# A change to a kernel

A Trainium2 kernel in raw Bass. Each change is traced through the code before it is run; then its result is given, and at the end why.

## The inputs

From the reference program:

~~~python
kernel_name = 'mk_lm_tower_d1_tok_ids768_r4_e2d473'
~~~

The reference program's inputs, by name, type and shape:

~~~text
x: int32 [16, 256]
L0_tok_emb: float32 [8000, 192]
L0_tok_Wq: float32 [192, 768]
L0_tok_bq: float32 [768]
L0_tok_Wk: float32 [192, 768]
L0_tok_bk: float32 [768]
L0_tok_Wv: float32 [192, 768]
L0_tok_bv: float32 [768]
L0_tok_Wo: float32 [768, 192]
L0_tok_bo: float32 [192]
L0_tok_W1: float32 [192, 768]
L0_tok_b1: float32 [768]
L0_tok_W2: float32 [768, 192]
L0_tok_b2: float32 [192]
L0_tok_ln1_w: float32 [256, 192]
L0_tok_ln1_b: float32 [256, 192]
L0_tok_ln2_w: float32 [256, 192]
L0_tok_ln2_b: float32 [256, 192]
L0_attn_Wq: float32 [192, 192]
L0_attn_bq: float32 [192]
L0_attn_Wk: float32 [192, 192]
L0_attn_bk: float32 [192]
L0_attn_Wv: float32 [192, 192]
L0_attn_bv: float32 [192]
L0_attn_Wpk: float32 [192, 192]
L0_attn_bpk: float32 [192]
L0_attn_Wpv: float32 [192, 192]
L0_attn_bpv: float32 [192]
L0_ffn_ln1_g: float32 [192]
L0_ffn_ln1_b: float32 [192]
L0_ffn_qkv_w: float32 [192, 576]
L0_ffn_qkv_b: float32 [576]
L0_ffn_proj_w: float32 [192, 192]
L0_ffn_proj_b: float32 [192]
L0_ffn_ln2_g: float32 [192]
L0_ffn_ln2_b: float32 [192]
L0_ffn_gate_w: float32 [192, 8]
L0_ffn_w1: float32 [8, 192, 768]
L0_ffn_b1: float32 [8, 768]
L0_ffn_w2: float32 [8, 768, 192]
L0_ffn_b2: float32 [8, 192]
~~~

## The kernel

This version passes the check below. Parts that the changes do not touch are left out, as marked.

~~~python
import concourse.bass as bass
from concourse import mybir
from contextlib import ExitStack
P = 128
B, S, D, H = 16, 256, 192, 768
V = 8000
C = 96
CK = (C, C + 1)
NT = S // P
HC = H // P
HEADS, HD = 12, 16
NJ = 3
NE = 8
CHUNK = 32
SLOTS = (0, 1)
ROUNDS = B // len(SLOTS)
STEP = 256
REG = B * S + STEP
MAX_STEPS = 2 * B * S // STEP + NE
MASKED = -1.0e30
TAKEN = -3.0e38
TAKEN_BELOW = -1.0e38
LN_EPS = 1e-5
CONSTS = {"ident": 128, "ones": 128, "mean": 128, "before": 128, "pos": 384, "mask": 384, "seq": 384,
          "phrase": 256, "real": 2, "expert": 8, "region": 8, "row": 1, "power": 4}
PE_STEPS = ["yT", "q1", "v1", "s1", "p1T", "a1", "stat1", "y1T", "f", "stat2",
            "hT", "ph", "q2", "q3", "v2", "pv", "phr", "s2", "wT", "sum",
            "xT", "qk0", "qk1", "qk2", "v3",
            "S0", "m0", "St0", "o0", "S1", "m1", "St1", "o1", "S2", "m2", "St2", "o2",
            "proj", "x2T", "logit", "rank"]
ACT_STEPS = ["yT", "v1", "p1", "y1T", "gelu", "hT", "v2", "pv", "e2", "wT",
             "xT", "qk1", "v3", "P0", "P1", "P2", "x2T", "eg"]
POOL_STEPS = ["idx", "r1", "r2", "r3", "r4", "r5", "base"]
DVE_STEPS = ["y", "q1", "max1", "p1T", "rr", "R1", "bs1", "mv1", "sq1", "st1", "nv1", "ve1", "z1", "y1",
             "R2", "bs2", "mv2", "sq2", "st2", "nv2", "ve2", "z2", "y2",
             "bs3", "mv3", "ve3", "h", "ph", "q2", "prod", "sc", "t1", "nm", "mr1", "t2", "mr2", "sel", "w",
             "den", "rden", "real", "u", "hn", "bs4", "mv4", "ve4", "x3", "qk0", "qk2",
             "max_0", "qm_0", "sh_0", "rc_0", "on_0", "max_1", "qm_1", "sh_1", "rc_1", "on_1",
             "max_2", "qm_2", "sh_2", "rc_2", "on_2",
             "xx", "bs5", "mv5", "ve5", "x2", "lg", "top", "ix", "ixf", "oh", "cnt", "dg",
             "pos", "run", "pick", "slotf", "slot", "slots", "g1a", "g1", "g2"]
EARLY = ["y", "yT", "q1", "s1", "p1T", "a1", "stat1", "y1", "y1T", "f", "stat2", "y2", "h", "h_ph", "q2", "s2",
         "w", "sum", "x3"]
LATE = ["xT", "qk", "S0", "m0", "St0", "o0", "S1", "m1", "St1", "o1", "S2", "m2", "St2", "o2",
        "proj", "x2", "x2T", "logit", "rank"]
TURNS = [x for pair in zip(LATE, EARLY) for x in pair]
class At:
    def __init__(self, names):
        self.names, self.next = names, {s: 0 for s in SLOTS}
    def step(self, s, name):
        assert self.names[self.next[s] % len(self.names)] == name, (name, self.names[self.next[s] % len(self.names)])
        self.next[s] += 1
        return 1
    def after(self, n, name):
        return n * len(self.names) + (self.names.index(name) + 1)
def block_kernel(nc, A, out):
    f32, i32, u32 = mybir.dt.float32, mybir.dt.int32, mybir.dt.uint32
    ACT = mybir.ActivationFunctionType
    ALU = mybir.AluOpType
    AX = mybir.AxisListType
    ctx = ExitStack()
    with ctx:
        def sb(name, shape, dt=f32):
            return ctx.enter_context(nc.sbuf_tensor(name, shape, dt))
        def two(name, shape, dt=f32):
            return [sb(f"{name}_{s}", shape, dt) for s in SLOTS]
        def sem(name):
            return ctx.enter_context(nc.semaphore(name))
        const = sb("const", [P, sum(CONSTS.values())])
        K, at = {}, 0
# ... lines 71 to 85 left out
        m_qk1, m_qk2, m_qpk = (sb(f"m_{x}", [C + 1, 2, D + 1]) for x in ("qk1", "qk2", "qpk"))
# ... lines 87 to 89 left out
        w_v3 = sb("w_v3", [C + 1, 2, D])
# ... lines 91 to 96 left out
        place = sb("place", [P, B, 2 * NT])
        place_t, place_s = sb("place_t", [P, B * 2 * NT]), sb("place_s", [P, B * 2 * NT])
        slot_of = sb("slot_of", [P, B, 2 * NT], u32)
        running = sb("running", [P, NE])
        emb = two("emb", [P, NT, D])
        idx = two("idx", [P, NT], i32)
        y, z, y2, h, hn, x3, x2, g_f = (two(x, [P, NT * D]) for x in ("y", "z", "y2", "h", "hn", "x3", "x2", "g_f"))
        xT = two("xT", [C + 1, 2, S])
        phT = two("phT", [C + 1, 2, S])
        qT = two("qT", [C + 1, 2, S])
        pr = two("pr", [C + 1, 2, S])
        vv, pv = two("vv", [P, NT, D]), two("pv", [P, NT, D])
        pP, pT = two("pP", [P, NT, S]), two("pT", [P, NT, S])
        sc, sr = two("sc", [P, 384]), two("sr", [P, 384])
        qk = two("qk", [P, NJ, 2, S])
        vx = two("vx", [P, NT, HEADS, 32])
        prob = two("prob", [P, 4, NT, S])
        mb = two("mb", [P, NT, P])
        sh = two("sh", [P, S])
        on = two("on", [P, NJ, S])
        sm = two("sm", [P, 96])
        top = two("top", [P, 2 * NT, 8])
        ix = two("ix", [P, NT, 8], u32)
# ... lines 120 to 125 left out
        ps = [ctx.enter_context(nc.psum_tensor(f"ps{s}", [P, 4, 512], f32)) for s in SLOTS]
        dram_x = nc.dram_tensor("expert_rows", [NE * REG, D], f32, kind="Internal").ap()
        dram_y = nc.dram_tensor("expert_results", [MAX_STEPS * STEP, D], f32, kind="Internal").ap()
        zeros = sb("zeros", [P, D])
        pad = sb("pad", [P, 2 * NE], u32)
        table = sb("table", [P, 4 * NE])
        steps_of = sb("steps_of", [P, 2 * NE], i32)
        ex, eT, eh, ey = h[0], xT[0], prob[0], y[0]
        eh = prob[0][:].rearrange("p i t n -> p (i t) n")
        back = [prob[1][:].rearrange("p i t n -> p (i t n)")[:, s * 4 * D:(s + 1) * 4 * D].rearrange("p (k d) -> p k d", d=D)
                for s in SLOTS]
        final = z
        def small(s, at, n=1):
            return sm[s][:, at:at + n]
        loaded = sem("weights_loaded")
        consts_loaded = sem("consts_loaded")
# ... lines 142 to 145 left out
        pe_done = [sem(f"pe_done_{s}") for s in SLOTS]
        act_done = [sem(f"act_done_{s}") for s in SLOTS]
# ... lines 148 to 150 left out
        scattered = [sem(f"scattered_{s}") for s in SLOTS]
        stored = sem("stored")
        dve_passed, pool_passed, pe_passed = sem("dve_passed"), sem("pool_passed"), sem("pe_passed")
# ... lines 154 to 164 left out
        final_free = [sem(f"final_free_{s}") for s in SLOTS]
        def each_step(eng, body, first=None):
            eng.wait_ge(ranked, 1)
            with eng.Fori(0, NE // 2) as pair:
                for par in range(2):
                    e = pair * 2 + par
                    count = eng.value_load(steps_of[0:1, bass.ds(e, 1)], min_val=1, max_val=B * S // STEP)
                    before = eng.value_load(steps_of[0:1, bass.ds(e + NE, 1)], min_val=0, max_val=MAX_STEPS - 1)
                    if first is not None:
                        first(par, e, before)
                    with eng.Fori(0, count) as t:
                        body(par, e, t, before + t)
        def total_steps(eng):
            return (eng.value_load(steps_of[0:1, NE - 1:NE], min_val=1, max_val=B * S // STEP)
                    + eng.value_load(steps_of[0:1, 2 * NE - 1:2 * NE], min_val=0, max_val=MAX_STEPS - 1))
        def staggered(eng, chain, now):
            running_chain, stage = {}, {}
            def half(late, early, n_late, n_early):
                if late is not None:
                    now[late] = n_late
                if early is not None:
                    now[early] = n_early
                    running_chain[early] = chain(early)
                    stage[early] = next(running_chain[early])
                for name in TURNS:
                    s = late if name in LATE else early
                    if s is not None and stage[s] == name:
                        stage[s] = next(running_chain[s], None)
            half(None, 0, None, 0)
            with eng.Fori(0, ROUNDS - 1) as n:
                half(0, 1, n, n)
                half(1, 0, n, n + 1)
            half(0, 1, ROUNDS - 1, ROUNDS - 1)
            half(1, None, ROUNDS - 1, None)
        pe_at, act_at, dve_at, pool_at = At(PE_STEPS), At(ACT_STEPS), At(DVE_STEPS), At(POOL_STEPS)
# ... lines 200 to 225 left out
            def load_rows(par, e, t, g):
                sp.wait_ge(x_turned, g + 1)
                sp.dma_start(ex[:].rearrange("p (t d) -> p t d", d=D),
                             dram_x[bass.ds(e * REG + t * STEP, STEP), :].rearrange("(t p) d -> p t d", p=P)).then_inc(x_loaded, 16)
# ... lines 230 to 246 left out
        def products(lhsT, rhs, n_chunks, width):
            for half in range(2):
                for k in range(n_chunks):
                    last = nc.tensor.matmul(ps[0][0:C + 1, half, 0:width],
                                            lhsT[:, k, half * C:half * C + C + 1], rhs[:, k, 0:width],
                                            start=(k == 0), stop=(k == n_chunks - 1))
            return last
# ... lines 254 to 256 left out
        def _(pe):
# ... lines 258 to 267 left out
            def transposes(s, src, bank):
                v = src[s][:].rearrange("p (t d) -> p t d", d=D)
                for c in range(2):
                    for t in range(NT):
                        last = nc.tensor.transpose(ps[s][0:C, bank, c * S + t * P:c * S + (t + 1) * P],
                                                   v[:, t, c * C:(c + 1) * C], ident)
                return last
            def project_T(s, w, act, bank):
                for m in range(2):
                    for c in range(2):
                        last = nc.tensor.matmul(ps[s][0:C + 1, bank, m * S:(m + 1) * S],
                                                w[0:CK[c], c, m * C:m * C + C + 1], act[s][0:CK[c], c, :],
                                                start=(c == 0), stop=(c == 1))
                return last
            def project(s, w, act, bank, rows=CK, width=D):
                for t in range(NT):
                    for c in range(2):
                        last = nc.tensor.matmul(ps[s][:, bank, t * width:(t + 1) * width],
                                                act[s][0:rows[c], c, t * P:(t + 1) * P], w[0:rows[c], c, :],
                                                start=(c == 0), stop=(c == 1))
                return last
            now = {}
            def dve(s, name):
                pe.wait_ge(dve_done[s], dve_at.after(now[s], name))
            def act(s, name):
                pe.wait_ge(act_done[s], act_at.after(now[s], name))
            def chain(s):
# ... lines 295 to 324 left out
                nc.tensor.matmul(ps[s][:, 2, 0:2], K["mean"], small(s, 8, 2), start=True,
                                 stop=True).then_inc(pe_done[s], pe_at.step(s, "stat1"))
                yield "y1T"
                dve(s, "y1")
                transposes(s, y, 0).then_inc(pe_done[s], pe_at.step(s, "y1T"))
                yield "f"
                act(s, "y1T")
                project(s, m_ff, xT, 3).then_inc(pe_done[s], pe_at.step(s, "f"))
                yield "stat2"
                dve(s, "sq2")
                nc.tensor.matmul(ps[s][:, 2, 0:2], K["mean"], small(s, 8, 2), start=True,
                                 stop=True).then_inc(pe_done[s], pe_at.step(s, "stat2"))
                yield "h"
                dve(s, "h")
# ... lines 339 to 346 left out
                act(s, "hT")
                project_T(s, m_qk2, xT, 2).then_inc(pe_done[s], pe_at.step(s, "q2"))
                project_T(s, m_qpk, xT, 3).then_inc(pe_done[s], pe_at.step(s, "q3"))
                project(s, w_v2, xT, 0).then_inc(pe_done[s], pe_at.step(s, "v2"))
                dve(s, "ph")
                project(s, w_pv, phT, 1).then_inc(pe_done[s], pe_at.step(s, "pv"))
                yield "s2"
                dve(s, "prod")
# ... lines 355 to 375 left out
                last.then_inc(pe_done[s], pe_at.step(s, "sum"))
                yield "xT"
                dve(s, "x3")
                transposes(s, h, 0).then_inc(pe_done[s], pe_at.step(s, "xT"))
                yield "qk"
                act(s, "xT")
                for j in range(NJ):
                    for r in range(2):
                        for c in range(2):
                            last = nc.tensor.matmul(ps[s][:, 1 + j, r * S:(r + 1) * S],
                                                    w_qk[0:CK[c], c, (2 * j + r) * P:(2 * j + r + 1) * P],
                                                    xT[s][0:CK[c], c, :], start=(c == 0), stop=(c == 1))
                    last.then_inc(pe_done[s], pe_at.step(s, f"qk{j}"))
                project(s, w_v3, xT, 0).then_inc(pe_done[s], pe_at.step(s, "v3"))
                for j in range(NJ):
                    yield f"S{j}"
                    if j == 0:
                        dve(s, "qk2")
                        act(s, "v3")
                    else:
                        dve(s, f"on_{j - 1}")
                    for t in range(NT):
                        for i in range(4):
                            q = slice(32 * i, 32 * i + 32)
                            last = nc.tensor.matmul(ps[s][:, i, t * S:(t + 1) * S], qk[s][q, j, 0, t * P:(t + 1) * P],
                                                    qk[s][q, j, 1, :], start=True, stop=True)
                    last.then_inc(pe_done[s], pe_at.step(s, f"S{j}"))
                    yield f"m{j}"
                    dve(s, f"max_{j}")
                    for t in range(NT):
                        last = nc.tensor.transpose(ps[s][:, 0, t * P:(t + 1) * P], mb[s][:, t, :], ident)
                    last.then_inc(pe_done[s], pe_at.step(s, f"m{j}"))
                    yield f"St{j}"
                    dve(s, f"qm_{j}")
                    for t in range(NT):
                        for i in range(4):
                            q = slice(32 * i, 32 * i + 32)
                            last = nc.tensor.matmul(ps[s][:, i, t * S:(t + 1) * S], qk[s][q, j, 1, t * P:(t + 1) * P],
                                                    qk[s][q, j, 0, :], start=True, stop=True)
                    last.then_inc(pe_done[s], pe_at.step(s, f"St{j}"))
                    yield f"o{j}"
                    act(s, f"P{j}")
                    for t in range(NT):
                        for i in range(4):
                            last = nc.tensor.matmul(ps[s][32 * i:32 * i + 32, 0, 0:S], vx[s][:, t, 4 * j + i, :],
                                                    prob[s][:, i, t, :], start=(t == 0), stop=(t == NT - 1))
                    last.then_inc(pe_done[s], pe_at.step(s, f"o{j}"))
                yield "proj"
                dve(s, "on_2")
                for t in range(NT):
                    for j in range(NJ):
                        last = nc.tensor.matmul(ps[s][:, 1, t * D:(t + 1) * D], on[s][:, j, t * P:(t + 1) * P],
# ... lines 428 to 430 left out
                dve(s, "x2")
                transposes(s, x2, 0).then_inc(pe_done[s], pe_at.step(s, "x2T"))
                yield "logit"
                act(s, "x2T")
                project(s, w_gate, xT, 2, rows=(C, C), width=NE).then_inc(pe_done[s], pe_at.step(s, "logit"))
                yield "rank"
                dve(s, "cnt")
                r = ps[s][:, 3, 0:3 * NE]
                nc.tensor.matmul(r[:, 0:NE], K["before"], cnt[s][:, 0, :], start=True, stop=True)
                nc.tensor.matmul(r[:, NE:2 * NE], K["before"], cnt[s][:, 1, :], start=True, stop=False)
                nc.tensor.matmul(r[:, NE:2 * NE], K["ones"], cnt[s][:, 0, :], start=False, stop=True)
                nc.tensor.matmul(r[:, 2 * NE:3 * NE], K["ones"], cnt[s][:, 0, :], start=True, stop=False)
                nc.tensor.matmul(r[:, 2 * NE:3 * NE], K["ones"], cnt[s][:, 1, :], start=False,
                                 stop=True).then_inc(pe_done[s], pe_at.step(s, "rank"))
            staggered(pe, chain, now)
            pe.sem_inc(x_turned, 1)
            rows = ex[:].rearrange("p (t d) -> p t d", d=D)
            def turn():
                for c in range(2):
                    for t in range(NT):
                        last = nc.tensor.transpose(ps[1][0:C, 2, c * S + t * P:c * S + (t + 1) * P],
                                                   rows[:, t, c * C:(c + 1) * C], ident)
                last.then_inc(x_turned, 1)
            pe.wait_ge(x_loaded, 16)
            turn()
            def weights(par, e, g):
                pe.wait_ge(e_loaded, e * 64 + 64)
                pe.sem_inc(pe_passed, 1)
            def step(par, e, t, g):
                def up(k):
                    w = e_w1[par][0:C, :].rearrange("p (c n) -> p c n", c=2)
                    for c in range(2):
                        last = nc.tensor.matmul(ps[0][:, k % 4, 0:STEP], w[:, c, k * P:(k + 1) * P], eT[0:C, c, :],
                                                start=(c == 0), stop=(c == 1))
                    last.then_inc(h_psum, 1)
                def down(k):
                    pe.wait_ge(h_ready, g * HC + (k + 1))
                    w = e_w2[par].rearrange("p (c n) -> p c n", c=HC)
                    for t_ in range(NT):
                        last = nc.tensor.matmul(ps[1][:, t_, 0:D], eh[:, k, t_ * P:(t_ + 1) * P], w[:, k, :],
                                                start=(k == 0), stop=(k == HC - 1))
                    return last
                pe.wait_ge(xT_ready, g + 1)
                up(0)
                for k in range(1, HC):
                    up(k)
                    if k == 1:
                        pe.wait_ge(y_ready, g + 1)
                    down(k - 1)
                pe.wait_ge(x_loaded, g * 16 + 32)
                turn()
                down(HC - 1).then_inc(y_psum, 1)
            each_step(pe, step, weights)
        @block.scalar
        def _(act):
            act.wait_ge(loaded, n_loaded)
            now = {}
            def pe(s, name):
                act.wait_ge(pe_done[s], pe_at.after(now[s], name))
            def dve(s, name):
                act.wait_ge(dve_done[s], dve_at.after(now[s], name))
            def copy_T(s, name):
                pe(s, name)
                nc.scalar.copy(xT[s][0:C, :, :], ps[s][0:C, 0, :]).then_inc(act_done[s], act_at.step(s, name))
            def affine_T(s, name, which):
                pe(s, name)
                for c in range(2):
                    last = nc.scalar.activation(xT[s][0:C, c, :], ps[s][0:C, 0, c * S:(c + 1) * S], ACT.Identity,
                                                bias=affine[:, c, which + 1:which + 2], scale=affine[:, c, which:which + 1])
                last.then_inc(act_done[s], act_at.step(s, name))
            def chain(s):
                yield "yT"
                copy_T(s, "yT")
                yield "q1"
                pe(s, "v1")
                nc.scalar.copy(vv[s][:], ps[s][:, 2, 0:NT * D]).then_inc(act_done[s], act_at.step(s, "v1"))
                yield "s1"
                dve(s, "max1")
                for t in range(NT):
                    last = nc.scalar.activation(pP[s][:, t, :], ps[s][:, 3, t * S:(t + 1) * S], ACT.Exp,
                                                bias=small(s, t), accum_out=small(s, 2 + t))
                last.then_inc(act_done[s], act_at.step(s, "p1"))
                yield "y1T"
                copy_T(s, "y1T")
                yield "f"
                pe(s, "f")
                nc.scalar.activation(g_f[s][:], ps[s][:, 3, 0:NT * D], ACT.Gelu).then_inc(
                    act_done[s], act_at.step(s, "gelu"))
                yield "h"
                copy_T(s, "hT")
                yield "q2"
                pe(s, "v2")
                nc.scalar.copy(vv[s][:], ps[s][:, 0, 0:NT * D]).then_inc(act_done[s], act_at.step(s, "v2"))
                pe(s, "pv")
                nc.scalar.copy(pv[s][:], ps[s][:, 1, 0:NT * D]).then_inc(act_done[s], act_at.step(s, "pv"))
                yield "s2"
                dve(s, "nm")
# ... lines 528 to 532 left out
                yield "w"
                pe(s, "wT")
                nc.scalar.copy(sr[s][:], ps[s][:, 3, 0:3 * P]).then_inc(act_done[s], act_at.step(s, "wT"))
                yield "xT"
                affine_T(s, "xT", 0)
                yield "qk"
                pe(s, "qk1")
                nc.scalar.copy(qk[s][:, 1, :, :], ps[s][:, 2, :]).then_inc(act_done[s], act_at.step(s, "qk1"))
                pe(s, "v3")
                nc.scalar.copy(vx[s][:, :, :, 0:HD],
                               ps[s][:, 0, 0:NT * D].rearrange("p (t h d) -> p t h d", t=NT, h=HEADS)).then_inc(
                    act_done[s], act_at.step(s, "v3"))
                for j in range(NJ):
                    yield f"St{j}"
                    pe(s, f"St{j}")
                    nc.scalar.activation(prob[s][:].rearrange("p i t n -> p (i t n)"),
                                         ps[s][:].rearrange("p i n -> p (i n)"), ACT.Exp, scale=HD ** -0.5).then_inc(
                        act_done[s], act_at.step(s, f"P{j}"))
                yield "x2T"
                affine_T(s, "x2T", 2)
                yield "logit"
                dve(s, "dg")
# ... lines 555 to 557 left out
            def weights(par, e, g):
                act.wait_ge(e_loaded, e * 64 + 64)
            def step(par, e, t, g):
                for k in range(HC):
                    act.wait_ge(h_psum, g * HC + (k + 1))
                    nc.scalar.activation(eh[:, k, :], ps[0][:, k % 4, 0:STEP], ACT.Gelu,
                                         bias=e_b1[par][:, k:k + 1]).then_inc(h_ready, 1)
            each_step(act, step, weights)
        @block.gpsimd
        def _(pool):
# ... lines 568 to 571 left out
            last.then_inc(pool_preset, 1)
            pool.wait_ge(consts_loaded, 32)
            def gather(s):
                for t in range(NT):
                    nc.gpsimd.indirect_dma_start(
                        out=emb[s][:, t, :], out_offset=None, in_=A["emb"],
                        in_offset=bass.IndirectOffsetOnAxis(ap=idx[s][:, t:t + 1].bitcast(u32), axis=0)).then_inc(gathered[s], 16)
            def load_expert(e, par):
                for dst, name in ((e_w1[par][0:C, :], "e_w1"), (e_w2[par], "e_w2"), (e_b1[par], "e_b1"), (e_b2[par], "e_b2")):
                    nc.gpsimd.dma_start(dst, A[name][bass.ds(e, 1), :, :].rearrange("e p n -> p (e n)")).then_inc(e_loaded, 16)
            pool.wait_ge(fold_cp, len(folds))
            for s in SLOTS:
                nc.gpsimd.tensor_copy(idx[s][:], ids[:, s * NT:(s + 1) * NT]).then_inc(pool_preset, 1)
                pool.wait_ge(pool_preset, 2 + s)
                gather(s)
            load_expert(0, 0)
            now = {}
            def dve(s, name):
                pool.wait_ge(dve_done[s], dve_at.after(now[s], name))
            def rsqrt(s, name, wait, at, width):
                dve(s, wait)
                nc.gpsimd.tensor_tensor(small(s, at + width, width), small(s, at, width), K["power"][:, 0:width],
                                        ALU.pow).then_inc(pool_done[s], pool_at.step(s, name))
            def chain(s):
                yield "y"
                dve(s, "y")
                nc.gpsimd.tensor_copy(idx[s][:], ids[:, bass.ds((now[s] + 1) * (2 * NT) + s * NT, NT)]).then_inc(
                    pool_done[s], pool_at.step(s, "idx"))
                pool.wait_ge(pool_done[s], pool_at.after(now[s], "idx"))
                pool.sem_inc(pool_passed, 1)
                gather(s)
                yield "stat1"
                rsqrt(s, "r1", "ve1", 14, 1)
                yield "stat2"
                rsqrt(s, "r2", "ve2", 14, 1)
                yield "y2"
                pool.wait_ge(scattered[s], now[s] * 64)
                rsqrt(s, "r3", "ve3", 20, 2)
                yield "sum"
                rsqrt(s, "r4", "ve4", 24, 4)
                yield "proj"
                rsqrt(s, "r5", "ve5", 20, 2)
                nc.gpsimd.tensor_tensor(base[:, bass.ds(now[s] * 2 + s, 1), :].rearrange("p b d -> p (b d)"), hn[s][:], x3[s][:],
# ... lines 615 to 617 left out
                pool.sem_inc(pool_passed, 1)
                for k in range(2):
                    for t in range(NT):
                        nc.gpsimd.indirect_dma_start(
                            out=dram_x, out_offset=bass.IndirectOffsetOnAxis(ap=slots[s][:, k * NT + t:k * NT + t + 1], axis=0),
                            in_=x2[s][:, t * D:(t + 1) * D], in_offset=None).then_inc(scattered[s], 16)
            staggered(pool, chain, now)
            pool.wait_ge(y_zeroed, 16)
            pool.wait_ge(padded_at, 1)
            for k in range(2 * NE):
                nc.gpsimd.indirect_dma_start(out=dram_x, out_offset=bass.IndirectOffsetOnAxis(ap=pad[:, k:k + 1], axis=0),
                                             in_=zeros[:], in_offset=None).then_inc(padded, 16)
            pool.sem_inc(y_free, 1)
            def next_weights(par, e, g):
                pool.wait_ge(y_psum, g + 1)
                pool.sem_inc(pool_passed, 1)
                load_expert((e + 1) % NE, 1 - par)
            def store(par, e, t, g):
                pool.wait_ge(y_ready, g + 2)
                pool.sem_inc(pool_passed, 1)
                row = nc.s_assert_within(g, 0, MAX_STEPS - 1, skip_runtime_bounds_check_because=(
                    "the experts' steps sum to MAX_STEPS at most: two rows for each token and a part of a step for each expert"))
                nc.gpsimd.dma_start(dram_y[bass.ds(row * STEP, STEP), :].rearrange("(t p) d -> p t d", p=P),
                                    ey[:].rearrange("p (t d) -> p t d", d=D)).then_inc(y_stored, 16)
                pool.wait_ge(y_stored, g * 16 + 16)
                pool.sem_inc(y_free, 1)
            each_step(pool, store, next_weights)
            pool.wait_ge(placed, 1)
            with pool.Fori(0, ROUNDS) as n:
                for s in SLOTS:
                    pool.wait_ge(back_free[s], n + 1)
                    nc.gpsimd.tensor_copy(slots[s][:], slot_of[:, bass.ds(n * 2 + s, 1), :].rearrange("p b k -> p (b k)")).then_inc(
                        back_idx, 1)
                    pool.wait_ge(back_idx, n * 2 + s + 1)
                    pool.sem_inc(pool_passed, 1)
                    for k in range(2 * NT):
# ... lines 654 to 657 left out
        def _(dve):
# ... lines 659 to 662 left out
            dve.wait_ge(consts_loaded, 32)
            nc.vector.tensor_copy(running[:], K["region"]).then_inc(dve_preset, 1)
            for k, (_, _, _, width, dst, bias) in enumerate(folds):
                dve.wait_ge(fold_mm, k + 1)
# ... lines 667 to 672 left out
            dve.wait_ge(dve_preset, 3)
            dve.wait_ge(pool_preset, 1 + len(SLOTS))
            dve.wait_ge(loaded, n_loaded)
            now = {}
            def pe(s, name):
                dve.wait_ge(pe_done[s], pe_at.after(now[s], name))
            def act(s, name):
                dve.wait_ge(act_done[s], act_at.after(now[s], name))
            def pool(s, name):
                dve.wait_ge(pool_done[s], pool_at.after(now[s], name))
            def mark(ins, s, name):
                ins.then_inc(dve_done[s], dve_at.step(s, name))
            def link(ins, s, name):
                mark(ins, s, name)
                dve.wait_ge(dve_done[s], dve_at.after(now[s], name))
            def plain():
                dve.sem_inc(dve_passed, 1)
            def tile(x, s, t):
                return x[s][:, t * D:(t + 1) * D]
            def sums2d(s, k):
                link(nc.vector.bn_stats(small(s, 32, 6), z[s][:]), s, f"bs{k}")
                mv = small(s, 8, 2)
                plain()
                link(nc.vector.bn_aggr(mv, small(s, 32, 6)), s, f"mv{k}")
                mark(nc.vector.scalar_tensor_tensor(mv[:, 1:2], mv[:, 0:1], mv[:, 0:1], mv[:, 1:2], ALU.mult, ALU.add),
                     s, f"sq{k}")
            def norm2d(s, k, w):
                pe(s, f"stat{k}")
                link(nc.vector.tensor_copy(small(s, 10, 2), ps[s][:, 2, 0:2]), s, f"st{k}")
                link(nc.vector.scalar_tensor_tensor(small(s, 12), small(s, 10), small(s, 10), small(s, 11),
                                                    ALU.mult, ALU.subtract), s, f"nv{k}")
                mark(nc.vector.tensor_scalar(small(s, 14), small(s, 12), -1.0, LN_EPS, ALU.mult, ALU.add), s, f"ve{k}")
                mark(nc.vector.scalar_tensor_tensor(z[s][:], z[s][:], small(s, 10), w[:], ALU.subtract, ALU.mult),
                     s, f"z{k}")
            def norm2d_out(s, k, b, dst):
                pool(s, f"r{k}")
                dve.wait_ge(dve_done[s], dve_at.after(now[s], f"z{k}"))
                link(nc.vector.scalar_tensor_tensor(dst[s][:], z[s][:], small(s, 15), b[:], ALU.mult, ALU.add),
                     s, f"y{k}")
            def row_stats(s, k, src):
                for t in range(NT):
                    last = nc.vector.bn_stats(small(s, 32 + 6 * t, 6), tile(src, s, t))
                link(last, s, f"bs{k}")
                plain()
                for t in range(NT):
                    last = nc.vector.bn_aggr(small(s, 16 + 2 * t, 2), small(s, 32 + 6 * t, 6))
                link(last, s, f"mv{k}")
            def variances(s):
                return sm[s][:, 16:20].rearrange("p (t x) -> p t x", x=2)[:, :, 1]
            def standardise(dst, src, s, r):
                for t in range(NT):
                    last = nc.vector.tensor_scalar(tile(dst, s, t), tile(src, s, t), small(s, 16 + 2 * t), small(s, r + t),
                                                   ALU.subtract, ALU.mult)
                return last
            def bands(x, s):
                return (x[s][:, 0:P], x[s][:, P:3 * P])
            def chain(s):
# ... lines 730 to 774 left out
                pe(s, "q3")
                dve.wait_ge(dve_done[s], dve_at.after(now[s], "ph"))
                mark(nc.vector.tensor_tensor(flat(pr[s]), ps[s][0:C + 1, 3, :], flat(phT[s]), ALU.mult), s, "prod")
                yield "s2"
# ... lines 779 to 808 left out
                link(nc.vector.tensor_tensor(small(s, 52, 2), small(s, 52, 2), small(s, 6, 2), ALU.add), s, "den")
                link(nc.vector.reciprocal(small(s, 54, 2), small(s, 52, 2)), s, "rden")
                link(nc.vector.tensor_tensor(small(s, 54, 2), small(s, 54, 2), K["real"], ALU.mult), s, "real")
# ... lines 812 to 824 left out
                     s, "ve4")
                yield "x3"
                pool(s, "r4")
                standardise(h, hn, s, 30)
                mark(standardise(x3, hn, s, 28), s, "x3")
                yield "qk"
                pe(s, "qk0")
                mark(nc.vector.tensor_copy(qk[s][:, 0, :, :].rearrange("p r n -> p (r n)"), ps[s][:, 1, :]), s, "qk0")
                pe(s, "qk2")
                mark(nc.vector.tensor_copy(qk[s][:, 2, :, :].rearrange("p r n -> p (r n)"), ps[s][:, 3, :]), s, "qk2")
                for j in range(NJ):
                    yield f"S{j}"
                    pe(s, f"S{j}")
                    mark(nc.vector.tensor_reduce(mb[s][:].rearrange("p t (i x) -> p t i x", x=32)[:, :, :, HD],
                                                 ps[s][:].rearrange("p i (t n) -> p t i n", t=NT), AX.X, ALU.max), s, f"max_{j}")
                    yield f"m{j}"
                    pe(s, f"m{j}")
                    q = qk[s][:, j, 0, :]
                    mark(nc.vector.tensor_tensor(q, ps[s][:, 0, 0:S], q, ALU.add), s, f"qm_{j}")
                    yield f"o{j}"
                    pe(s, f"o{j}")
                    plain()
                    link(nc.vector.stream_shuffle(sh[s][:], ps[s][:, 0, 0:S], [HD + i % HD for i in range(32)]), s, f"sh_{j}")
                    link(nc.vector.reciprocal(sh[s][:], sh[s][:]), s, f"rc_{j}")
# ... lines 849 to 871 left out
                    last = nc.vector.tensor_tensor(oh[s][:, k, :, :], K["expert"].unsqueeze(1).to_broadcast([P, NT, NE]),
                                                   chosen[:, k, :].unsqueeze(2).to_broadcast([P, NT, NE]), ALU.is_equal)
# ... lines 874 to 896 left out
            def link_v(ins):
                v_links[0] += 1
                ins.then_inc(v_chain, 1)
                dve.wait_ge(v_chain, v_links[0])
            for k in range(2):
                last = nc.vector.tensor_scalar(table[:, k * NE:(k + 1) * NE], running[:], K["row"], float(k * P), ALU.add, ALU.add)
            link_v(last)
            nc.vector.tensor_copy(pad[:], table[:, 0:2 * NE]).then_inc(padded_at, 1)
            link_v(nc.vector.tensor_tensor(table[:, 2 * NE:3 * NE], running[:], K["region"], ALU.subtract))
# ... lines 906 to 915 left out
            def spread(g):
                dve.wait_ge(x_turned, g + 2)
                for c in range(2):
                    last = nc.vector.tensor_scalar(eT[0:C, c, :], ps[1][0:C, 2, c * S:(c + 1) * S], affine[:, c, 2:3],
                                                   affine[:, c, 3:4], ALU.mult, ALU.add)
                last.then_inc(xT_ready, 1)
            def weights(par, e, g):
                dve.wait_ge(e_loaded, e * 64 + 64)
                dve.sem_inc(dve_passed, 1)
            def step(par, e, t, g):
                spread(g + 1)
                dve.wait_ge(y_psum, g + 1)
                dve.wait_ge(y_free, g + 1)
                nc.vector.tensor_tensor(ey[:].rearrange("p (t d) -> p t d", d=D), ps[1][:, 0:2, 0:D],
                                        e_b2[par].unsqueeze(1).to_broadcast([P, NT, D]), ALU.add).then_inc(y_ready, 1)
            spread(0)
            shift, jump = table[:, 3 * NE:4 * NE], table[:, 0:NE]
            link_v(nc.vector.scalar_tensor_tensor(shift, table[:, 2 * NE:3 * NE], float(STEP), K["region"], ALU.mult,
                                                  ALU.subtract))
# ... lines 935 to 964 left out
def flat(x):
    x = x[:] if not isinstance(x, bass.AP) else x
    return x.rearrange("p a b -> p (a b)")
def constants(np):
# ... lines 969 to 980 left out
    for t in range(1, S):
        first = (t - 1) // CHUNK * CHUNK
        own = 0 if t <= P else P
        ph[first - own:t - own, t] = 1.0 / (t - first)
    c["phrase"] = ph
    c["real"] = np.stack([np.arange(P) > 0, np.ones(P)], 1)
    c["expert"] = np.tile(np.arange(NE), (P, 1))
    c["region"] = np.tile(np.arange(NE) * REG, (P, 1))
    c["row"] = p
    c["power"] = np.full((P, 4), -0.5)
    return np.concatenate([c[name].astype(f) for name in CONSTS], 1)
def layouts(np, inp):
    g = {k: np.ascontiguousarray(v) for k, v in inp.items()}
# ... lines 994 to 1005 left out
    a["bo"], a["b2"] = g[t + "bo"][None, :], g[t + "b2"][None, :]
    a["a_wq"], a["a_wk"], a["a_wpk"] = (rows(g[n + w], g[n + b]).T.reshape(2, C, D + 1).transpose(1, 0, 2) for w, b in
                                        (("Wq", "bq"), ("Wk", "bk"), ("Wpk", "bpk")))
    a["w_v2"], a["w_pv"] = rows(g[n + "Wv"], g[n + "bv"]), rows(g[n + "Wpv"], g[n + "bpv"])
    w = rows(g[m + "qkv_w"], g[m + "qkv_b"])
    qk = np.zeros((D + 1, NJ, 2, 4, 32), f)
    qk[..., :HD] = w[:, :2 * D].reshape(D + 1, 2, NJ, 4, HD).transpose(0, 2, 1, 3, 4)
    qk[D, :, 1, :, HD] = -1.0
    a["w_qk"] = qk.reshape(D + 1, -1)
    a["w_v3"] = w[:, 2 * D:]
    proj = np.zeros((4, 32, NJ, D), f)
    proj[:, :HD] = g[m + "proj_w"].reshape(NJ, 4, HD, D).transpose(1, 2, 0, 3)
    proj[0, HD, 0] = g[m + "proj_b"]
    a["w_proj"] = proj.reshape(P, NJ, D)
# ... lines 1020 to 1028 left out
def kernel(**inputs):
    import numpy as np
    import concourse.bacc as bacc
    from concourse.bass_utils import run_bass_kernel_spmd as run
    nc = bacc.Bacc("TRN2", target_bir_lowering=False, num_devices=1)
    arrays = layouts(np, {k: np.asarray(v) for k, v in inputs.items()})
    A = {k: nc.dram_tensor(f"in_{k}", v.shape, mybir.dt.from_np(v.dtype), kind="ExternalInput").ap() for k, v in arrays.items()}
    out = nc.dram_tensor("result", (B, S, D), mybir.dt.float32, kind="ExternalOutput").ap()
    block_kernel(nc, A, out)
    r = run(nc, [{f"in_{k}": v for k, v in arrays.items()}], core_ids=[0])
    return r.results[0]["result"]
~~~

## The check

Each version is built for the chip and then run in the instruction-level simulator with its race detector on. The run must end, and the outputs must be finite and agree with the reference within bounds. A version can fail by a data race, a semaphore race, a deadlock, NaN or inf, wrong values, a read of memory that it has not written, or a refusal by the build. The simulator fills memory that was never written with NaN and refuses most reads of bytes that still belong to an earlier tile.

## Change 1, to the kernel above

~~~diff
--- before.py
+++ after.py
@@ -22,19 +22,19 @@
 TAKEN_BELOW = -1.0e38
 LN_EPS = 1e-5
 CONSTS = {"ident": 128, "ones": 128, "mean": 128, "before": 128, "pos": 384, "mask": 384, "seq": 384,
-          "phrase": 256, "real": 2, "expert": 8, "region": 8, "row": 1, "power": 4}
+          "phrase": 256, "real": 2, "head": 4, "expert": 8, "region": 8, "row": 1, "power": 4}
 PE_STEPS = ["yT", "q1", "v1", "s1", "p1T", "a1", "stat1", "y1T", "f", "stat2",
             "hT", "ph", "q2", "q3", "v2", "pv", "phr", "s2", "wT", "sum",
-            "xT", "qk0", "qk1", "qk2", "v3",
+            "xT", "v3", "qk0", "qk1", "qk2",
             "S0", "m0", "St0", "o0", "S1", "m1", "St1", "o1", "S2", "m2", "St2", "o2",
             "proj", "x2T", "logit", "rank"]
 ACT_STEPS = ["yT", "v1", "p1", "y1T", "gelu", "hT", "v2", "pv", "e2", "wT",
-             "xT", "qk1", "v3", "P0", "P1", "P2", "x2T", "eg"]
+             "xT", "v3", "km1", "q", "P0", "P1", "P2", "x2T", "eg"]
 POOL_STEPS = ["idx", "r1", "r2", "r3", "r4", "r5", "base"]
 DVE_STEPS = ["y", "q1", "max1", "p1T", "rr", "R1", "bs1", "mv1", "sq1", "st1", "nv1", "ve1", "z1", "y1",
              "R2", "bs2", "mv2", "sq2", "st2", "nv2", "ve2", "z2", "y2",
              "bs3", "mv3", "ve3", "h", "ph", "q2", "prod", "sc", "t1", "nm", "mr1", "t2", "mr2", "sel", "w",
-             "den", "rden", "real", "u", "hn", "bs4", "mv4", "ve4", "x3", "qk0", "qk2",
+             "den", "rden", "real", "u", "hn", "bs4", "mv4", "ve4", "x3", "km0", "km2",
              "max_0", "qm_0", "sh_0", "rc_0", "on_0", "max_1", "qm_1", "sh_1", "rc_1", "on_1",
              "max_2", "qm_2", "sh_2", "rc_2", "on_2",
              "xx", "bs5", "mv5", "ve5", "x2", "lg", "top", "ix", "ixf", "oh", "cnt", "dg",
@@ -100,17 +100,20 @@
         running = sb("running", [P, NE])
         emb = two("emb", [P, NT, D])
         idx = two("idx", [P, NT], i32)
-        y, z, y2, h, hn, x3, x2, g_f = (two(x, [P, NT * D]) for x in ("y", "z", "y2", "h", "hn", "x3", "x2", "g_f"))
+        y, z, y2, h, hn, x3, x2 = (two(x, [P, NT * D]) for x in ("y", "z", "y2", "h", "hn", "x3", "x2"))
         xT = two("xT", [C + 1, 2, S])
         phT = two("phT", [C + 1, 2, S])
-        qT = two("qT", [C + 1, 2, S])
-        pr = two("pr", [C + 1, 2, S])
+        early = two("early", [P, 8 * S + 6 * P + NT * D])
+        keys = [early[s][:, 0:NJ * 4 * S].rearrange("p (j i n) -> p j i n", j=NJ, i=4) for s in SLOTS]
+        pP, pT = ([early[s][:, (2 * k) * S:(2 * k + 2) * S].rearrange("p (t n) -> p t n", t=NT) for s in SLOTS] for k in range(2))
+        pr, qT = ([early[s][0:C + 1, (2 * k) * S:(2 * k + 2) * S].rearrange("p (c n) -> p c n", c=2) for s in SLOTS]
+                  for k in range(2, 4))
+        sc, sr = ([early[s][:, 8 * S + k * 3 * P:8 * S + (k + 1) * 3 * P] for s in SLOTS] for k in range(2))
+        g_f = [early[s][:, 8 * S + 6 * P:] for s in SLOTS]
         vv, pv = two("vv", [P, NT, D]), two("pv", [P, NT, D])
-        pP, pT = two("pP", [P, NT, S]), two("pT", [P, NT, S])
-        sc, sr = two("sc", [P, 384]), two("sr", [P, 384])
-        qk = two("qk", [P, NJ, 2, S])
+        queries = two("queries", [P, NJ, S])
         vx = two("vx", [P, NT, HEADS, 32])
-        prob = two("prob", [P, 4, NT, S])
+        prob = two("prob", [P, NT, 4, S])
         mb = two("mb", [P, NT, P])
         sh = two("sh", [P, S])
         on = two("on", [P, NJ, S])
@@ -131,8 +134,8 @@
         table = sb("table", [P, 4 * NE])
         steps_of = sb("steps_of", [P, 2 * NE], i32)
         ex, eT, eh, ey = h[0], xT[0], prob[0], y[0]
-        eh = prob[0][:].rearrange("p i t n -> p (i t) n")
-        back = [prob[1][:].rearrange("p i t n -> p (i t n)")[:, s * 4 * D:(s + 1) * 4 * D].rearrange("p (k d) -> p k d", d=D)
+        eh = prob[0][:].rearrange("p t i n -> p (t i) n")
+        back = [prob[1][:].rearrange("p t i n -> p (t i n)")[:, s * 4 * D:(s + 1) * 4 * D].rearrange("p (k d) -> p k d", d=D)
                 for s in SLOTS]
         final = z
         def small(s, at, n=1):
@@ -379,6 +382,7 @@
                 transposes(s, h, 0).then_inc(pe_done[s], pe_at.step(s, "xT"))
                 yield "qk"
                 act(s, "xT")
+                project(s, w_v3, xT, 0).then_inc(pe_done[s], pe_at.step(s, "v3"))
                 for j in range(NJ):
                     for r in range(2):
                         for c in range(2):
@@ -386,19 +390,18 @@
                                                     w_qk[0:CK[c], c, (2 * j + r) * P:(2 * j + r + 1) * P],
                                                     xT[s][0:CK[c], c, :], start=(c == 0), stop=(c == 1))
                     last.then_inc(pe_done[s], pe_at.step(s, f"qk{j}"))
-                project(s, w_v3, xT, 0).then_inc(pe_done[s], pe_at.step(s, "v3"))
                 for j in range(NJ):
                     yield f"S{j}"
                     if j == 0:
-                        dve(s, "qk2")
-                        act(s, "v3")
+                        dve(s, "km2")
+                        act(s, "q")
                     else:
                         dve(s, f"on_{j - 1}")
                     for t in range(NT):
-                        for i in range(4):
-                            q = slice(32 * i, 32 * i + 32)
-                            last = nc.tensor.matmul(ps[s][:, i, t * S:(t + 1) * S], qk[s][q, j, 0, t * P:(t + 1) * P],
-                                                    qk[s][q, j, 1, :], start=True, stop=True)
+                        for i in (0, 2):
+                            last = nc.tensor.matmul(ps[s][:, 2 * t + i // 2, :], queries[s][:, j, t * P:(t + 1) * P],
+                                                    keys[s][:, j, i:i + 2, :].rearrange("p i n -> p (i n)"),
+                                                    start=True, stop=True)
                     last.then_inc(pe_done[s], pe_at.step(s, f"S{j}"))
                     yield f"m{j}"
                     dve(s, f"max_{j}")
@@ -409,16 +412,16 @@
                     dve(s, f"qm_{j}")
                     for t in range(NT):
                         for i in range(4):
-                            q = slice(32 * i, 32 * i + 32)
-                            last = nc.tensor.matmul(ps[s][:, i, t * S:(t + 1) * S], qk[s][q, j, 1, t * P:(t + 1) * P],
-                                                    qk[s][q, j, 0, :], start=True, stop=True)
+                            last = nc.tensor.matmul(ps[s][:, 2 * t + i // 2, i % 2 * S:(i % 2 + 1) * S],
+                                                    keys[s][:, j, i, t * P:(t + 1) * P], queries[s][:, j, :],
+                                                    start=True, stop=True)
                     last.then_inc(pe_done[s], pe_at.step(s, f"St{j}"))
                     yield f"o{j}"
                     act(s, f"P{j}")
                     for t in range(NT):
                         for i in range(4):
                             last = nc.tensor.matmul(ps[s][32 * i:32 * i + 32, 0, 0:S], vx[s][:, t, 4 * j + i, :],
-                                                    prob[s][:, i, t, :], start=(t == 0), stop=(t == NT - 1))
+                                                    prob[s][:, t, i, :], start=(t == 0), stop=(t == NT - 1))
                     last.then_inc(pe_done[s], pe_at.step(s, f"o{j}"))
                 yield "proj"
                 dve(s, "on_2")
@@ -536,16 +539,20 @@
                 yield "xT"
                 affine_T(s, "xT", 0)
                 yield "qk"
-                pe(s, "qk1")
-                nc.scalar.copy(qk[s][:, 1, :, :], ps[s][:, 2, :]).then_inc(act_done[s], act_at.step(s, "qk1"))
                 pe(s, "v3")
                 nc.scalar.copy(vx[s][:, :, :, 0:HD],
                                ps[s][:, 0, 0:NT * D].rearrange("p (t h d) -> p t h d", t=NT, h=HEADS)).then_inc(
                     act_done[s], act_at.step(s, "v3"))
+                pe(s, "qk1")
+                for i in range(4):
+                    last = nc.scalar.activation(keys[s][:, 1, i, :], ps[s][:, 2, 0:S], ACT.Copy, scale=K["head"][:, i:i + 1])
+                last.then_inc(act_done[s], act_at.step(s, "km1"))
+                pe(s, "qk2")
+                nc.scalar.copy(queries[s][:], ps[s][:, 1:4, S:2 * S]).then_inc(act_done[s], act_at.step(s, "q"))
                 for j in range(NJ):
                     yield f"St{j}"
                     pe(s, f"St{j}")
-                    nc.scalar.activation(prob[s][:].rearrange("p i t n -> p (i t n)"),
+                    nc.scalar.activation(prob[s][:].rearrange("p t i n -> p (t i n)"),
                                          ps[s][:].rearrange("p i n -> p (i n)"), ACT.Exp, scale=HD ** -0.5).then_inc(
                         act_done[s], act_at.step(s, f"P{j}"))
                 yield "x2T"
@@ -605,7 +612,6 @@
                 yield "stat2"
                 rsqrt(s, "r2", "ve2", 14, 1)
                 yield "y2"
-                pool.wait_ge(scattered[s], now[s] * 64)
                 rsqrt(s, "r3", "ve3", 20, 2)
                 yield "sum"
                 rsqrt(s, "r4", "ve4", 24, 4)
@@ -621,6 +627,8 @@
                         nc.gpsimd.indirect_dma_start(
                             out=dram_x, out_offset=bass.IndirectOffsetOnAxis(ap=slots[s][:, k * NT + t:k * NT + t + 1], axis=0),
                             in_=x2[s][:, t * D:(t + 1) * D], in_offset=None).then_inc(scattered[s], 16)
+                pool.wait_ge(scattered[s], (now[s] + 1) * 64)
+                pool.sem_inc(pool_passed, 1)
             staggered(pool, chain, now)
             pool.wait_ge(y_zeroed, 16)
             pool.wait_ge(padded_at, 1)
@@ -828,18 +836,18 @@
                 standardise(h, hn, s, 30)
                 mark(standardise(x3, hn, s, 28), s, "x3")
                 yield "qk"
-                pe(s, "qk0")
-                mark(nc.vector.tensor_copy(qk[s][:, 0, :, :].rearrange("p r n -> p (r n)"), ps[s][:, 1, :]), s, "qk0")
-                pe(s, "qk2")
-                mark(nc.vector.tensor_copy(qk[s][:, 2, :, :].rearrange("p r n -> p (r n)"), ps[s][:, 3, :]), s, "qk2")
+                for j in (0, 2):
+                    pe(s, f"qk{j}")
+                    mark(nc.vector.tensor_tensor(keys[s][:, j, :, :], ps[s][:, 1 + j, 0:S].unsqueeze(1).to_broadcast([P, 4, S]),
+                                                 K["head"].unsqueeze(2).to_broadcast([P, 4, S]), ALU.mult), s, f"km{j}")
                 for j in range(NJ):
                     yield f"S{j}"
                     pe(s, f"S{j}")
                     mark(nc.vector.tensor_reduce(mb[s][:].rearrange("p t (i x) -> p t i x", x=32)[:, :, :, HD],
-                                                 ps[s][:].rearrange("p i (t n) -> p t i n", t=NT), AX.X, ALU.max), s, f"max_{j}")
+                                                 ps[s][:].rearrange("p (t h) (i n) -> p t (h i) n", t=NT, n=S), AX.X, ALU.max), s, f"max_{j}")
                     yield f"m{j}"
                     pe(s, f"m{j}")
-                    q = qk[s][:, j, 0, :]
+                    q = queries[s][:, j, :]
                     mark(nc.vector.tensor_tensor(q, ps[s][:, 0, 0:S], q, ALU.add), s, f"qm_{j}")
                     yield f"o{j}"
                     pe(s, f"o{j}")
@@ -984,6 +992,7 @@
         ph[first - own:t - own, t] = 1.0 / (t - first)
     c["phrase"] = ph
     c["real"] = np.stack([np.arange(P) > 0, np.ones(P)], 1)
+    c["head"] = np.arange(P)[:, None] // 32 == np.arange(4)[None, :]
     c["expert"] = np.tile(np.arange(NE), (P, 1))
     c["region"] = np.tile(np.arange(NE) * REG, (P, 1))
     c["row"] = p
@@ -1009,8 +1018,8 @@
     a["w_v2"], a["w_pv"] = rows(g[n + "Wv"], g[n + "bv"]), rows(g[n + "Wpv"], g[n + "bpv"])
     w = rows(g[m + "qkv_w"], g[m + "qkv_b"])
     qk = np.zeros((D + 1, NJ, 2, 4, 32), f)
-    qk[..., :HD] = w[:, :2 * D].reshape(D + 1, 2, NJ, 4, HD).transpose(0, 2, 1, 3, 4)
-    qk[D, :, 1, :, HD] = -1.0
+    qk[..., :HD] = w[:, :2 * D].reshape(D + 1, 2, NJ, 4, HD).transpose(0, 2, 1, 3, 4)[:, :, ::-1]
+    qk[D, :, 0, :, HD] = -1.0
     a["w_qk"] = qk.reshape(D + 1, -1)
     a["w_v3"] = w[:, 2 * D:]
     proj = np.zeros((4, 32, NJ, D), f)
~~~

### Trace

1. Diff, in order.
 - `CONSTS` gains `"head": 4`. `PE_STEPS` moves `v3` before `qk0`. `ACT_STEPS` becomes `xT, v3, km1, q, P0…`. `DVE_STEPS` swaps `qk0, qk2` for `km0, km2`.
 - SBUF: `early` (3200 floats per slot) now holds `pP, pT, pr, qT, sc, sr, g_f` and, over them, `keys`. `queries` replaces `qk`. `prob` becomes `[P, NT, 4, S]`, with new views for `eh` and `back`.
 - PE: `v3` (bank 0) comes first. S and St are full 128-row matmuls into bank `2*t + i//2`. The o matmuls index `prob[:, t, i]`.
 - ACT: `v3`, four `km1` activations on bank 2, then `q` on banks 1 to 3.
 - Pool: the `scattered` wait moves from `y2` to the chain's end, with a `pool_passed` increment.
 - DVE: `km0`, `km2`, a new reduce view, and `queries` in `qm`.
 - Host: `c["head"]`, a reversed q/k axis, and the -1 column at index 0.

2. Space. Removed: `g_f` 3072 B, `pP`/`pT` 8192, `qT`/`pr` 8192, `sc`/`sr` 6144, `qk` 12288, in all 37888 B per partition. Added: `early` 25600, `queries` 6144, const 16, in all 31760. It shrinks.

3. Step names against code. PE issues xT, v3, qk0, qk1, qk2, S0. ACT issues xT, v3, km1, q, P0, and only the last of the four km1 activations increments. DVE issues x3, km0, km2, max_0. Each agrees with its list, so the `At.step` assertions hold on the printed lines. Parts of the chains are left out.

4. Views of `early`: pP 0:512, pT 512:1024, pr 1024:1536, qT 1536:2048, sc 2048:2432, sr 2432:2816, g_f 2816:3200. `keys` is 0:3072, so j=0 lies on pP/pT, j=1 on pr/qT, and j=2 on sc/sr and 256 columns of g_f. `flat` accepts an AP, so `flat(pr[s])` builds. Rows C+1 and above of pr/qT are never used under those names.

5. Can `keys` overwrite live early data? `km0` waits `pe qk0`. PE reached qk0 after `dve(s, "x3")` and `act(s, "xT")`, and its own sum matmuls precede. Thus the early-stage DVE, ACT and PE accesses of this slot are behind it. `km1` waits `pe qk1`, later still. In the other direction, round n+1's first printed writes (pP by ACT after `max1`, gelu after `pe f`) follow PE steps issued after St2 of round n, and the Trainium skill states that matmuls complete in program order. For n=0, 3 and 7 a slot always finishes late before it starts early again. This aliasing is ordered.

6. Weights. After the transpose, the shape is (D+1, NJ, 2, 4, HD), and `[:, :, ::-1]` puts k at 0 and q at 1. The -1 lands on k's column HD. So `ps[:, 1+j, 0:S]` is keys and `S:2*S` is queries, as the consumers take them. `proj_b` and `vx` are untouched.

7. `head[p, i] = (p // 32 == i)`, bool turned to float by `astype(f)`, width 4 as declared. Keys of head i are zero outside rows 32i..32i+31, so a 128-row contraction gives that head only. Every row of the PSUM source was written by the matmul, so zero times it is finite.

8. S, t=1, i=2: bank 3, 512 columns, heads 2 and 3; one bank exactly. The reduce view `(t h) (i n) -> t (h i) n` has strides 1024 for t and 256 for the merged h,i, so head = 2h+i, which matches `mb`. The transpose puts head i's maximum on row 32i+HD of bank 0, and `qm` adds it to the same row of `queries`. Key row -1 subtracts it.

9. St, t=1, i=3: flat offset 3*512+256 = 1792; `prob` at t=1, i=3 is 1024+768 = 1792. The flat Exp copy agrees, and o reads `prob[:, 1, 3, :]`. `eh` still has 8 rows of 256 for HC=6; `back` covers the same bytes.

10. Operand legality. km0 takes one PSUM and one SBUF tensor, broadcast, output fp32 SBUF. km1 is an activation whose scale is a [128,1] SBUF operand, which the skill allows. `q` reads a three-bank strided pattern, 3x256, in range.

11. Pool. The removed wait was `now*64` before r3. The new one is `(now+1)*64` after the four scatters of this round, 16 each: 64 at round 0, 256 at round 3, 512 at round 7. No later scatter of that slot can contribute. x2 and slots of round n+1 are rewritten only after later Pool steps (r5 for x2). The wait depends on DMAs already issued, so it makes no cycle. The slot views are safe.

12. PSUM writes around qk. v3 goes to bank 0 after `act xT` has read it. ACT reads bank 0 while PE fills 1 to 3: disjoint. qk1 fills bank 2 while DVE reads bank 1, and qk2 fills bank 3 while ACT km1 reads bank 2: disjoint. S0 writes all four banks after `dve(s, "km2")` and `act(s, "q")`, which cover both readers.

13. Do ACT and DVE meet in one bank? ACT: `pe(s, "qk2")`, then `nc.scalar.copy(queries[s][:], ps[s][:, 1:4, S:2 * S])`, reading banks 1, 2 and 3. DVE: `pe(s, "qk2")`, then `tensor_tensor(keys[s][:, 2], ps[s][:, 3, 0:S]…)`, reading bank 3. Round 0, slot 0: both wait for the same PE count, the 24 + 1 th of pe_done, and there is no `dve(s, …)` wait on ACT or `act(s, …)` wait on DVE between x3 and S0. Columns differ, 0:256 against 256:512, but the bank and all four quadrants are the same. km0 on bank 1 likewise has no order with `q`.

14. Can timing keep them apart? Before `q`, ACT does v3 and four 256-column activations, roughly 0.3 to 0.5 us each after qk1. DVE's km2 runs 1024 elements at 1x, above 1 us, after qk2. Nothing enforces a gap, and overlap is plausible each round. The replaced code had ACT on banks 2 and 0 and DVE on 1 and 3, never shared. The skill page on PSUM says two engines on one bank and quadrant collide, reads against reads included, whatever the columns, and that readers then get wrong data.

15. Is anything met earlier? Steps 2 to 12 give no build error, deadlock, uninitialised read or wrong index. The early half of slot 0 runs first and, but for Pool's removed `scattered` wait (for 0 there), is changed only in addresses; its unordered accesses would have to lie in unseen lines.

16. Weighing. The layout, weights and semaphore counts are consistent. One fault stands: the unordered ACT `q` copy and DVE `km2` (and `km0`) on banks 3 and 1 of one slot. It carries no value hazard, as both only read, so the verdict hinges on bank conflicts between readers being reported, which the chip does. The forecast is a bank conflict at the first qk stage; the main doubt is whether the detector counts two reads.

Verdict before the run: it fails with a data race (chance of passing: 42 in 100).

### Result

The version failed with a data race.

~~~text
PsumBankConflict: PSUM bank conflict (core 0): Activation READ(ps0) and the earlier DVE READ(ps0) both use PSUM bank 1, partitions 0-31, and nothing orders them: the earlier instruction is DVE instruction #82 and engine Activation is only synchronized with DVE instructions through #80.
Prior Instruction I-2605 : DVE TensorTensor wait:S[pe_done_0]>=R[DVE_tmp_2602] out=[dt.float32@early_0_set:[[3200, 128], [1, 1024]]] in=[dt.float32@ps0_set+512:[[2048, 128], [0, 4], [1, 256]], dt.float32@const_set+1922:[[1947, 128], [1, 4], [0, 256]]] op=AluOpType.mult  update:S[dve_done_0]++1
Current Instruction I-1545 : ACT TensorCopy wait:S[pe_done_0]>=R[Activation_tmp_1542] out=[dt.float32@queries_0_set:[[768, 128], [1, 768]]] in=[dt.float32@ps0_set+768:[[2048, 128], [512, 3], [1, 256]]]  update:S[act_done_0]++1
~~~

## Trying a fix

Step 13 found this fault. The message names its bank 1 case: Activation I-1545, the `queries` copy, against DVE I-2605, `km0`, instruction #82, with Activation synchronized only through #80. A repair must also order bank 3; one ACT wait on `km2` covers both DVE reads.

~~~diff
--- before.py
+++ after.py
@@ -549,4 +549,5 @@
                 last.then_inc(act_done[s], act_at.step(s, "km1"))
                 pe(s, "qk2")
+                dve(s, "km2")
                 nc.scalar.copy(queries[s][:], ps[s][:, 1:4, S:2 * S]).then_inc(act_done[s], act_at.step(s, "q"))
                 for j in range(NJ):
~~~

DVE marks `km0` before `km2`, so the wait puts both reads before the copy. `km2` needs only PE's `qk2`, and S0 still waits for `q`, so no cycle appears and no count or space changes. The remaining risk is a second fault behind this one: the views of `early` against left-out accesses, or the moved `scattered` wait. Both look ordered on the printed lines. Chance of passing: 85 in 100.

The patched version passed the check.

The pass confirms that the wait on `km2` orders the copy behind both DVE reads, in banks 1 and 3. It cures the fault, though the patched version was not run on a chip. It gives up the overlap of that copy with the two multiplies. The forecast's "Both look ordered on the printed lines" cannot hold for "left-out accesses", which are not printed; that part was a guess.

## Why change 1 failed

The deciding rule is from the Trainium skill's PSUM page: two engines on one bank and quadrant must be ordered, reads against reads included, whatever the columns. Before the change no order was needed here, because ACT copied bank 2 whole and DVE banks 1 and 3.

A chip would be harmed if the accesses overlap: `PSUM_COLLISION`, with colliding reads mostly wrong (not run).

The trace in hindsight. The forecast was right, and step 13 decided it. Its count of 25 for `qk2` recounts correctly, as do the bytes in step 2.

Step 16 is false in "It carries no value hazard, as both only read": colliding reads return wrong data, as step 14 itself says. Step 5 is empty for one of its samples in "For n=0, 3 and 7 a slot always finishes late before it starts early again": `ROUNDS` is 8, so round 7 is the last and no early half follows it. For n=0 and 3 the order holds as stated.

Step 5 also leans on left-out chain lines for the early accesses; the patched version passed with the views of `early` unchanged. The first result settles step 16's doubt: two reads are reported.

To carry over. When a copy is merged to span several PSUM banks, list every other engine that reads or writes any of those banks in the same 32-partition quadrants and find the wait that orders each pair; disjoint columns and read-only access do not excuse a missing one.
